# A change to a kernel

A Trainium2 kernel in Tile. Each change is traced through the code before it is run; then its result is given, and at the end why.

## The kernel

This version passes the check below. Parts that the changes do not touch are left out, as marked.

~~~python
import math
from contextlib import ExitStack
import concourse.bass as bass
import concourse.tile as tile
from concourse import mybir
from concourse.masks import make_identity
from concourse._compat import with_exitstack
F32 = mybir.dt.float32
F16 = mybir.dt.float16
BF16 = mybir.dt.bfloat16
I32 = mybir.dt.int32
AF = mybir.ActivationFunctionType
ALU = mybir.AluOpType
AX = mybir.AxisListType
PSUM = bass.MemoryType.PSUM
P = 128
PACK = 8
BITS = 4
MAXQ = 15
EPS = 1e-5
CB = 512
@with_exitstack
def general_block(
    ctx: ExitStack, tc, x, wqkv, bqkv, wo, bo, g_qw, g_sc, g_qz, g_idx, u_qw, u_sc, u_qz, u_idx,
    d_qw, d_sc, d_qz, d_idx, out, xt, ident,
):
    nc = tc.nc
    B, S, H = x.shape
    D = wo.shape[0]
    INTER = g_qw.shape[1]
    NTOK = B * S
    TB = 512
    NB = NTOK // TB
    TPB = TB // P
    KC = H // P
    FC = (INTER + P - 1) // P
    NCB = (INTER + CB - 1) // CB
    FPB = CB // P
    QT = S // P
    BPS = S // TB
    ISD = 1.0 / math.sqrt(D)
    def fw(fc):
        return min(P, INTER - fc * P)
    of = out.flatten_outer_dims()
    const = ctx.enter_context(tc.tile_pool(name="g_const", bufs=1))
    xnp = ctx.enter_context(tc.tile_pool(name="g_xnp", bufs=2))
    small = ctx.enter_context(tc.tile_pool(name="g_small", bufs=4))
    ps_mm = ctx.enter_context(tc.tile_pool(name="g_ps_mm", bufs=2, space=PSUM))
    ps_acc = ctx.enter_context(tc.tile_pool(name="g_ps_acc", bufs=2, space=PSUM))
    ps_tr = ctx.enter_context(tc.tile_pool(name="g_ps_tr", bufs=2, space=PSUM))
    wg = {}
    wu = {}
    for n in range(NCB):
        w = min(CB, INTER - n * CB)
        for kc in range(KC):
            wg[kc, n] = const.tile([P, w], F32, tag=f"wg{kc}_{n}", name=f"wg{kc}_{n}")
            wu[kc, n] = const.tile([P, w], F32, tag=f"wu{kc}_{n}", name=f"wu{kc}_{n}")
    wd = [const.tile([P, H], F32, tag=f"wd{fc}", name=f"wd{fc}") for fc in range(FC)]
    hG = [
        const.tile([P, min(4, FC - 4 * g), TB], F32, tag=f"hG{g}", name=f"hG{g}") for g in range((FC + 3) // 4)
    ]
    hT = [hG[fc // 4][:, fc % 4, :] for fc in range(FC)]
    wqkv_sb = const.tile([P, KC, 3 * D], F32, tag="wqkv", name="wqkv_sb")
    wo_sb = const.tile([P, H], F32, tag="wo", name="wo_sb")
    bo_sb = const.tile([P, H], F32, tag="bo", name="bo_sb")
    bqk_sb = const.tile([P, 2], F32, tag="bqk", name="bqk_sb")
    bv_sb = const.tile([P, D], F32, tag="bv", name="bv_sb")
    def norm_t(blk):
        mv = small.tile([P, TPB, 2], F32, tag="mv", name=f"mv_{blk}")
        for i in range(TPB):
            st = small.tile([P, 6], F32, tag="st", name=f"st_{blk}_{i}")
            nc.vector.bn_stats(st, xt[blk * TPB + i])
            nc.vector.bn_aggr(mv[:, i, :], st)
        ve = small.tile([P, TPB], F32, tag="ve", name=f"ve_{blk}")
        nc.vector.tensor_scalar(ve, mv[:, :, 1], EPS, None, ALU.add)
        sd = small.tile([P, TPB], F32, tag="sd", name=f"sd_{blk}")
        nc.scalar.activation(sd, ve, AF.Sqrt)
        r0 = small.tile([P, TPB], F32, tag="r0", name=f"r0_{blk}")
        nc.vector.reciprocal(r0, sd)
        t = small.tile([P, TPB], F32, tag="t", name=f"t_{blk}")
        nc.vector.tensor_mul(t, r0, r0)
        nc.vector.tensor_mul(t, t, ve)
        nc.vector.tensor_scalar(t, t, -0.5, 1.5, ALU.mult, ALU.add)
        r = small.tile([P, TPB], F32, tag="r", name=f"r_{blk}")
        nc.vector.tensor_mul(r, r0, t)
        xnT = xnp.tile([P, KC, TB], F32, tag="xnT", name=f"xnT_{blk}")
        for i in range(TPB):
            xn = xnp.tile([P, H], F32, tag="xn", name=f"xn_{blk}_{i}")
            nc.vector.tensor_scalar(
                xn, xt[blk * TPB + i], mv[:, i, 0:1], r[:, i : i + 1], ALU.subtract, ALU.mult
            )
            pt = ps_tr.tile([P, KC, P], F32, tag="tr", name=f"pt_{blk}_{i}")
            for kc in range(KC):
                nc.tensor.transpose(pt[:, kc, :], xn[:, kc * P : (kc + 1) * P], ident)
            nc.vector.tensor_copy(xnT[:, :, i * P : (i + 1) * P], pt)
        return xnT
    def gate_up(blk, xnT, dq=None):
        for fc in range(FC):
            w = fw(fc)
            n, c = fc // FPB, (fc % FPB) * P
            gu = ps_mm.tile([P, 2 * TB], F32, tag="mm", name=f"gu_{blk}_{fc}")
# ... lines 102 to 112 left out
            sg = xnp.tile([P, TB], F32, tag="sg", name=f"sg_{blk}_{fc}")
            nc.scalar.activation(sg[:w], gu[:w, 0:TB], AF.Silu)
            nc.vector.tensor_mul(hT[fc][:w], sg[:w], gu[:w, TB : 2 * TB])
    def down(blk, store):
        for i in range(TPB):
            t = blk * TPB + i
            po = ps_acc.tile([P, H], F32, tag="acc", name=f"po_{blk}_{i}")
# ... lines 120 to 131 left out
    GW = {"g": (0, g_sc, g_qz, g_idx), "u": (32, u_sc, u_qz, u_idx), "d": (64, d_sc, d_qz, d_idx)}
    NG = {k: v[1].shape[0] for k, v in GW.items()}
    NP = 64 + NG["d"]
    with tc.tile_pool(name="g_dqc", bufs=1) as dqc, tc.tile_pool(name="g_dqp", bufs=2) as dqp:
        s_all = dqc.tile([NP, INTER], F32, tag="s_all", name="s_all")
        z_all = dqc.tile([NP, INTER], BF16, tag="z_all", name="z_all")
        oh = dqc.tile([NP, INTER], F32, tag="oh", name="oh")
        ohb = dqc.tile([NP, INTER], BF16, tag="ohb", name="ohb")
        sh = dqc.tile([P, 1], I32, tag="sh", name="sh")
        with tc.tile_pool(name="g_prep", bufs=1) as prep:
            qz = prep.tile([NP, INTER // PACK], I32, tag="qz", name="qz")
            idx = prep.tile([NP, INTER], I32, tag="idx", name="idx")
            neg = prep.tile([NP, INTER], F32, tag="neg", name="neg")
            gno = prep.tile([NP, 1], I32, tag="gno", name="gno")
            gnf = prep.tile([NP, 1], F32, tag="gnf", name="gnf")
            ng = prep.tile([NP, 1], F32, tag="ng", name="ng")
            ng1 = prep.tile([NP, 1], F32, tag="ng1", name="ng1")
# ... lines 149 to 154 left out
            for p0, sc, zz, ix in GW.values():
                G, K = sc.shape[0], ix.shape[0]
# ... lines 157 to 176 left out
        def dequant(which, kc, c0, dest):
# ... lines 178 to 183 left out
            raw = dqp.tile([P, CB], I32, tag="raw", name=f"raw_{nm}", bufs=2)
# ... lines 185 to 190 left out
            q = dqp.tile([P, CB], I32, tag="q", name=f"q_{nm}", bufs=1)
# ... lines 192 to 194 left out
            ps = ps_tr.tile([P, CB], F32, tag="tr", name=f"ps_{nm}")
            pz = ps_acc.tile([P, CB], F32, tag="acc", name=f"pz_{nm}")
# ... lines 197 to 203 left out
            qd = dqp.tile([P, CB], F32, tag="qd", name=f"qd_{nm}", bufs=1)
            nc.vector.tensor_tensor(qd[:rows, :w], q[:rows, :w], pz[:rows, :w], ALU.subtract)
            nc.vector.tensor_tensor(dest[:rows], qd[:rows, :w], ps[:rows, :w], ALU.mult)
        def col_block(n):
            return [
                lambda which=which, kc=kc, wt=wt: dequant(which, kc, n * CB, wt[kc, n])
                for which, wt in (("g", wg), ("u", wu))
                for kc in range(KC)
            ]
# ... lines 213 to 221 left out
        for fc in range(FC):
            slots.setdefault(2 * fc + 1, []).append(lambda fc=fc: dequant("d", fc, 0, wd[fc]))
        def dq_slot(fc, half):
            for work in slots.get(2 * fc + half, []):
                work()
# ... lines 227 to 242 left out
    with tc.tile_pool(name="g_att", bufs=1) as att, tc.tile_pool(name="g_attp", bufs=2) as attp:
        for b in range(B):
            b0 = b * BPS
            qT, kT, v = [], [], []
            for j in range(BPS):
                xa = att_x[b0 + j]
                for nm, col, dst in (("q", 0, qT), ("k", 1, kT)):
                    pq = ps_acc.tile([P, TB], F32, tag="acc", name=f"p{nm}_{b}_{j}")
# ... lines 251 to 258 left out
                    tt = att.tile([P, TB], F32, tag=f"{nm}{j}", name=f"{nm}T_{b}_{j}")
                    nc.vector.tensor_scalar(tt, pq, bqk_sb[:, col : col + 1], None, ALU.add)
                    dst.append(tt)
                pv = ps_acc.tile([P, TPB, D], F32, tag="acc", name=f"pv_{b}_{j}")
# ... lines 263 to 271 left out
                vt = att.tile([P, TPB, D], F32, tag=f"v{j}", name=f"v_{b}_{j}")
# ... lines 273 to 275 left out
            def scores(i):
                sc = ps_mm.tile([P, S], F32, tag="mm", name=f"sc_{b}_{i}")
# ... lines 278 to 282 left out
                mx = small.tile([P, 1], F32, tag="mx", name=f"mx_{b}_{i}")
                nc.vector.tensor_reduce(mx, sc, AX.X, ALU.max)
                nmx = small.tile([P, 1], F32, tag="nmx", name=f"nmx_{b}_{i}")
                nc.vector.tensor_scalar(nmx, mx, -ISD, None, ALU.mult)
                pr = attp.tile([P, S], F32, tag="pr", name=f"pr_{b}_{i}")
                sm = small.tile([P, 1], F32, tag="sm", name=f"sm_{b}_{i}")
                nc.scalar.activation(pr, sc, AF.Exp, bias=nmx, scale=ISD, accum_out=sm)
                rs = small.tile([P, 1], F32, tag="rs", name=f"rs_{b}_{i}", bufs=QT)
# ... lines 291 to 294 left out
            def probs_t(i, pr):
                c = (i % TPB) * P
                for g in range(QT // 4):
                    pt = ps_tr.tile([P, 4, P], F32, tag="tr", name=f"ppt_{b}_{i}_{g}")
                    for kk in range(4):
                        kt = 4 * g + kk
                        nc.tensor.transpose(pt[:, kk, :], pr[:, kt * P : (kt + 1) * P], ident)
                    if g % 2:
                        nc.scalar.copy(hG[g][:, :, c : c + P], pt)
                    else:
                        nc.vector.tensor_copy(hG[g][:, :, c : c + P], pt)
            def attend(j, rss):
                po = ps_acc.tile([P, TB], F32, tag="acc", name=f"pav_{b}_{j}")
# ... lines 308 to 315 left out
                oT = attp.tile([P, TB], F32, tag="oT", name=f"oT_{b}_{j}")
                nc.vector.tensor_copy(oT, po)
                for i in range(TPB):
                    t = b * QT + j * TPB + i
                    pw = ps_acc.tile([P, H], F32, tag="acc", name=f"pw_{b}_{j}_{i}")
# ... lines 321 to 341 left out
SMIN, SMAX = 2.0**-14, 2.0**-6
XS = 2.0**10
HS = 2.0
QS = 2.0**4
WS = 2.0**10
OS = 2.0**-24
LNP = 14 * math.log(2.0)
class Fast:
    def __init__(self, tc, ins, out):
        self.tc, self.nc = tc, tc.nc
        (self.x, self.wqkv, self.bqkv, self.wo, self.bo, self.g_qw, self.g_sc, self.g_qz, self.g_idx,
         self.u_qw, self.u_sc, self.u_qz, self.u_idx, self.d_qw, self.d_sc, self.d_qz, self.d_idx) = ins
        self.out = out
        self.B, self.S, self.H = self.x.shape
        self.D = self.wo.shape[0]
        self.INTER = self.g_qw.shape[1]
        self.NTOK = self.B * self.S
        self.KC = self.H // P
        self.FC = (self.INTER + P - 1) // P
        self.GD = self.d_sc.shape[0]
        self.NU = self.NTOK // 512
        self.blocks = [(0, 128), (128, 128), (256, 256), (512, 512), (1024, self.INTER - 1024)]
    def hold(self, ins, anchor):
        if anchor is not None:
            self.tc.add_manual_dep(
                ins.ins, anchor.ins.name,
                mybir.DependencyInfo(mybir.DependencyClass.NoSync, mybir.DependencyReason.DATA),
                reason="order of issue",
            )
        return ins
    def fw(self, fc):
        return min(P, self.INTER - fc * P)
    def load_x(self, p, anchor=None):
        xf = self.x.flatten_outer_dims()
        ins = self.nc.sync.dma_start(
            self.xp[p], xf[2 * p * P : 2 * (p + 1) * P, :].rearrange("(t p) c -> p t c", p=P)
        )
        self.hold(ins, anchor)
    def before(self, const, ctx):
        nc, tc = self.nc, self.tc
        KC, FC, H, INTER, GD = self.KC, self.FC, self.H, self.INTER, self.GD
        FCP = FC * P
        xf = self.x.flatten_outer_dims()
        pre = ctx.enter_context(tc.tile_pool(name="pre", bufs=1))
        pps = ctx.enter_context(tc.tile_pool(name="pre_ps", bufs=1, space=PSUM))
        self.xp = [const.tile([P, 2, H], F32, tag=f"x{i}", name=f"x{i}") for i in range(self.NTOK // P // 2)]
        self.xt = [self.xp[i // 2][:, i % 2, :] for i in range(self.NTOK // P)]
        for i in range(4):
            eng = nc.sync if i % 2 == 0 else nc.scalar
            eng.dma_start(self.xt[i], xf[i * P : (i + 1) * P, :])
        flat = lambda s: s.rearrange("g c -> (g c)").rearrange("(p j) -> p j", p=P)
        ga = pre.tile([P, 2, KC], I32, name="ga")
        gd = pre.tile([32, INTER // 32], I32, name="gd")
        nc.gpsimd.dma_start(ga[:, 0, :], self.g_idx.rearrange("(p j) -> p j", p=P))
        nc.gpsimd.dma_start(ga[:, 1, :], self.u_idx.rearrange("(p j) -> p j", p=P))
        nc.gpsimd.dma_start(gd, self.d_idx.rearrange("(p j) -> p j", p=32))
        sc = pre.tile([P, 2, KC * INTER // P], F32, name="sc")
        nc.sync.dma_start(sc[:, 0, :], flat(self.g_sc))
        nc.sync.dma_start(sc[:, 1, :], flat(self.u_sc))
        nr = (GD - 1) * H // P
        self.sd = const.tile([P, 2, nr], F32, tag="sd", name="sd")
        for j in range(2):
            nc.sync.dma_start(self.sd[:, j, :], flat(self.d_sc[j : GD - 1 + j, :]))
        NP = 64 + GD
        self.gw = {"g": (0, KC), "u": (32, KC), "d": (64, GD)}
        self.raw0 = self.xp[7].bitcast(I32)
        self.s_all = [self.xp[5].rearrange("p t c -> p (t c)"), self.xp[6].rearrange("p t c -> p (t c)")]
        cut = self.s_all[0].shape[1]
        nc.vector.memset(self.s_all[1][:, INTER - cut : FCP - cut], SMAX)
        for kc in range(KC):
            self.load_raw([("g", kc, 0), ("u", kc, 0)], P, self.raw0[:, :, kc * P : (kc + 1) * P])
            if kc == 1:
                for k, s in (("g", self.g_sc), ("u", self.u_sc)):
                    p0, G = self.gw[k]
                    nc.sync.dma_start(self.s_all[0][p0 : p0 + G, :], s[:, :cut])
                    nc.sync.dma_start(self.s_all[1][p0 : p0 + G, : INTER - cut], s[:, cut:])
        self.ident = const.tile([P, P], F32, tag="ident", name="ident")
        make_identity(nc, self.ident)
        self.sh = const.tile([P, 1], I32, tag="sh", name="sh")
        nc.gpsimd.iota(self.sh, pattern=[[0, 1]], base=0, channel_multiplier=1)
        nc.vector.tensor_scalar(self.sh, self.sh, PACK - 1, 2, ALU.bitwise_and, ALU.logical_shift_left)
        self.qz = const.tile([NP, INTER // PACK], I32, tag="qz", name="qz")
        nc.vector.memset(self.qz, 0)
        for k, z in (("g", self.g_qz), ("u", self.u_qz), ("d", self.d_qz)):
            p0, G = self.gw[k]
            nc.gpsimd.dma_start(self.qz[p0 : p0 + G, : z.shape[1]], z)
        pl = pre.tile([P, 1], F32, name="pl")
        nc.vector.memset(pl, 0.0)
        nc.scalar.activation(pl, pl, AF.Silu)
        ea = pre.tile([P, 2, KC], I32, name="ea")
        ed = pre.tile([32, INTER // 32], I32, name="ed")
        nc.gpsimd.iota(ea, pattern=[[0, 2], [1, KC]], base=0, channel_multiplier=KC)
        nc.gpsimd.iota(ed, pattern=[[1, INTER // 32]], base=0, channel_multiplier=INTER // 32)
        nc.vector.tensor_scalar(ea, ea, 7, None, ALU.logical_shift_right)
        nc.vector.tensor_scalar(ed, ed, 7, None, ALU.logical_shift_right)
        bad = pre.tile([P, 6], F32, name="bad")
        nea = pre.tile([P, 2, KC], F32, name="nea")
        ned = pre.tile([32, INTER // 32], F32, name="ned")
        nc.vector.memset(bad, 0.0)
        nc.vector.tensor_tensor(nea, ga, ea, ALU.not_equal)
        nc.vector.tensor_tensor(ned, gd, ed, ALU.not_equal)
        nc.vector.tensor_reduce(bad[:, 0:1], nea, AX.XY, ALU.max)
        nc.vector.tensor_reduce(bad[:32, 1:2], ned, AX.X, ALU.max)
        lim = pre.tile([P, 4], F32, name="lim")
        for j, sv in enumerate((sc.rearrange("p j r -> p (j r)"), self.sd.rearrange("p j r -> p (j r)"))):
            sq = pre.tile([P, sv.shape[1]], F32, name=f"sq{j}")
            nc.vector.tensor_tensor(sq, sv, sv, ALU.mult)
            nc.vector.tensor_reduce(lim[:, j : j + 1], sq, AX.X, ALU.min)
            nc.vector.tensor_reduce(lim[:, 2 + j : 3 + j], sq, AX.X, ALU.max)
        nc.vector.tensor_scalar(bad[:, 2:4], lim[:, 0:2], SMIN * SMIN, None, ALU.is_lt)
        nc.vector.tensor_scalar(bad[:, 4:6], lim[:, 2:4], SMAX * SMAX, None, ALU.is_gt)
        b1 = pre.tile([P, 1], F32, name="b1")
        nc.vector.tensor_reduce(b1, bad, AX.X, ALU.max)
        ones = pre.tile([P, 1], F32, name="ones")
        nc.gpsimd.memset(ones, 1.0)
        pf = pps.tile([1, 1], F32, name="pf")
        nc.tensor.matmul(pf, b1, ones, start=True, stop=True)
        self.flag = const.tile([1, 1], I32, tag="flag", name="flag")
        nc.vector.tensor_copy(self.flag, pf)
        self.small = const
        self.mv0, self.y0 = self.norm_stats(0, "f0")
    def start(self, pool):
        nc = self.nc
        KC, FC, H, INTER, GD = self.KC, self.FC, self.H, self.INTER, self.GD
        mv, y = self.mv0, self.y0
        z, sel = self.zeros(pool)
        nb = pool.tile([P, 4], F32, name="nb")
        nc.vector.scalar_tensor_tensor(nb, mv[:, :, 0], -1.0, y, ALU.mult, ALU.mult)
        tr = [self.ps.tile([P, 512], F32, tag="gu", name=f"tr{kc}", bufs=4) for kc in range(KC)]
        for i in range(4):
            xn = self.ln.tile([P, H], F32, tag="xn", name=f"xn0_{i}")
            if i % 2:
                nc.vector.tensor_scalar(
                    xn, self.xt[i], mv[:, i, 0:1], y[:, i : i + 1], ALU.subtract, ALU.mult
                )
            else:
                nc.scalar.activation(
                    xn, self.xt[i], AF.Identity, bias=nb[:, i : i + 1], scale=y[:, i : i + 1]
                )
            for kc in range(KC):
                nc.tensor.transpose(
                    tr[kc][:, i * P : (i + 1) * P], xn[:, kc * P : (kc + 1) * P], self.ident
                )
        for kc in range(KC):
            nc.scalar.copy(self.xT0[:, kc, :], tr[kc])
            nc.vector.tensor_tensor(self.xT0[:, KC + kc, :], tr[kc], self.xT0[:, kc, :], ALU.subtract)
        pz = self.ps.tile([P, 2, 512], F32, tag="d", name="pz")
        for kc in range(KC):
            c = slice(kc * P, (kc + 1) * P)
            for j, p0 in enumerate((0, 32)):
                nc.tensor.matmul(
                    pz[:, j, c], sel[p0 : p0 + KC, kc, :], z[p0 : p0 + KC, 0:P],
                    start=(kc == 0), stop=True, skip_group_check=True,
                )
            q = pool.tile([P, 2, P], I32, tag="q", name=f"q0_{kc}", bufs=2)
            nc.vector.tensor_scalar(
                q, self.raw0[:, :, c], self.sh, MAXQ, ALU.logical_shift_right, ALU.bitwise_and
            )
            nc.vector.tensor_tensor(self.iw[kc, 0], q, pz[:, :, c], ALU.subtract)
        pst = self.ps.tile([P, 2, 512], F32, tag="d", name="pst")
        sT = pool.tile([P, 2, FC, KC], F32, name="sT")
        for h, p0 in ((0, 0), (1, 32)):
            for fc in range(FC):
                s, c = self.s_all[fc // 8], fc % 8 * P
                nc.tensor.transpose(
                    pst[:, h, fc * KC : (fc + 1) * KC], s[p0 : p0 + KC, c : c + P],
                    self.ident[p0 : p0 + KC, p0 : p0 + KC],
                )
            nc.vector.tensor_copy(
                sT[:, h], pst[:, h, 0 : FC * KC].rearrange("p (f k) -> p f k", k=KC)
            )
        nc.vector.reciprocal(self.rho, sT[:, :, :, 1:KC])
        nc.vector.tensor_tensor(self.rho, self.rho, sT[:, :, :, 0 : KC - 1], ALU.mult)
        nc.vector.tensor_scalar(self.sF[:, 0, :], sT[:, 0, :, KC - 1], 1.0 / XS, None, ALU.mult)
        nc.vector.tensor_scalar(self.sF[:, 1, :], sT[:, 1, :, KC - 1], HS / XS, None, ALU.mult)
        nr = (GD - 1) * H // P
        rr = pool.tile([P, nr], F32, name="rr")
        nc.vector.reciprocal(rr, self.sd[:, 1, :])
        nc.vector.tensor_tensor(rr, rr, self.sd[:, 0, :], ALU.mult)
        nc.sync.dma_start(self.rd_d, rr)
    def norm_stats(self, u, tag):
        nc = self.nc
        mv = self.small.tile([P, 4, 2], F32, tag="mv", name=f"mv_{tag}")
        for i in range(4):
            st = self.small.tile([P, 6], F32, tag="st", name=f"st_{tag}_{i}", bufs=2)
            nc.vector.bn_stats(st, self.xt[4 * u + i])
            nc.vector.bn_aggr(mv[:, i, :], st)
        ve = self.small.tile([P, 4], F32, tag="ve", name=f"ve_{tag}")
        nc.vector.tensor_scalar(ve, mv[:, :, 1], EPS, None, ALU.add)
        y = self.small.tile([P, 4], F32, tag="y", name=f"y_{tag}")
        yi = self.small.tile([P, 4], I32, tag="yi", name=f"yi_{tag}")
        t = self.small.tile([P, 4], F32, tag="t", name=f"t_{tag}")
        nc.vector.tensor_scalar(yi, ve.bitcast(I32), 1, None, ALU.logical_shift_right)
        nc.vector.tensor_scalar(y.bitcast(I32), yi, -1.0, float(0x5F3759DF), ALU.mult, ALU.add)
        nc.vector.tensor_scalar(ve, ve, -0.5, None, ALU.mult)
        for n in range(3):
            nc.vector.tensor_tensor(t, y, y, ALU.mult)
            nc.vector.tensor_tensor(t, t, ve, ALU.mult)
            nc.vector.scalar_tensor_tensor(y, t, 1.5, y, ALU.add, ALU.mult)
        nc.vector.tensor_scalar(y, y, XS, None, ALU.mult)
        return mv, y
    def norm_t(self, u, tag, xT):
        nc = self.nc
        mv, y = self.norm_stats(u, tag)
        for i in range(4):
            xn = self.ln.tile([P, self.H], F32, tag="xn", name=f"xn_{tag}_{i}")
            nc.vector.tensor_scalar(
                xn, self.xt[4 * u + i], mv[:, i, 0:1], y[:, i : i + 1], ALU.subtract, ALU.mult
            )
            hl = self.ln.tile([P, 2, self.H], F16, tag="hl", name=f"hl_{tag}_{i}")
            nc.scalar.copy(hl[:, 0, :], xn)
            nc.gpsimd.tensor_tensor(hl[:, 1, :], xn, hl[:, 0, :], ALU.subtract)
            nc.sync.dma_start(
                xT[:, :, i * P : (i + 1) * P], hl.rearrange("p a c -> p (a c)"), transpose=True
            )
    def zeros(self, pool):
        nc = self.nc
        KC, INTER, GD = self.KC, self.INTER, self.GD
        NP, W = 64 + GD, INTER // PACK
        z = pool.tile([NP, INTER], F16, name="z")
        zw = z.rearrange("g (c j) -> g j c", j=PACK)
        h = W // 2
        for c0 in (0, h):
            zi = self.f4.tile([NP, PACK, h], I32, tag="f4", name=f"zi_{c0}")
            for j in range(PACK):
                nc.vector.tensor_scalar(
                    zi[:, j, :], self.qz[:, c0 : c0 + h], BITS * j, MAXQ,
                    ALU.logical_shift_right, ALU.bitwise_and,
                )
            nc.scalar.activation(zw[:, :, c0 : c0 + h], zi, AF.Copy, bias=1.0)
        sel = pool.tile([32 + KC, KC, P], F16, name="sel")
        for k in ("g", "u"):
            p0, G = self.gw[k]
            nc.scalar.copy(
                sel[p0 : p0 + G],
                self.ident[p0 : p0 + G, p0 : p0 + G].unsqueeze(2).to_broadcast([G, G, P]),
            )
            nc.sync.dma_start(self.z_gu["gu".index(k)], z[p0 : p0 + G, :])
        p0, G = self.gw["d"]
        nc.sync.dma_start(self.z_d, z[p0 : p0 + G, : self.H])
        return z, sel
    def load_raw(self, parts, w, raw):
        nc = self.nc
        for j, (k, kc, c0) in enumerate(parts):
            qw = {"g": self.g_qw, "u": self.u_qw, "d": self.d_qw}[k]
            ncol = qw.shape[1]
            rows = min(P, qw.shape[0] * PACK - kc * P)
            nc.sync.dma_start(
                raw[:rows, j, :w],
                bass.AP(
                    tensor=qw.tensor,
                    offset=qw.offset + kc * (P // PACK) * ncol + c0,
                    ap=[[ncol, rows // PACK], [0, PACK], [1, w]],
                ),
            )
    def unpack(self, parts, w, dest, pool):
# ... lines 598 to 600 left out
        k, kc, c0 = parts[0]
        rows = min(P, {"d": self.INTER}.get(k, self.H) - kc * P)
        raw = pool.tile([P, 2, CB], I32, tag="raw", name=f"raw_{nm}", bufs=3)
        z = pool.tile([P, 2, CB], F16, tag="zb", name=f"zb_{nm}", bufs=3)
# ... lines 605 to 611 left out
        q = pool.tile([P, 2, CB], I32, tag="q", name=f"q_{nm}", bufs=2)
        q16 = pool.tile([P, 2, CB], F16, tag="q16", name=f"q16_{nm}", bufs=2)
        nc.vector.tensor_scalar(
            q[:rows, :n, :w], raw[:rows, :n, :w], self.sh[:rows], MAXQ,
            ALU.logical_shift_right, ALU.bitwise_and,
        )
        nc.scalar.copy(q16[:rows, :n, :w], q[:rows, :n, :w])
        return nc.vector.tensor_tensor(
            dest[:rows], q16[:rows, :n, :w], z[:rows, :n, :w], ALU.subtract
        )
    def after(self, ctx):
        nc, tc = self.nc, self.tc
        KC, FC, H, INTER, GD, D = self.KC, self.FC, self.H, self.INTER, self.GD, self.D
        base = ctx.enter_context(tc.tile_pool(name="base", bufs=1))
        self.small = ctx.enter_context(tc.tile_pool(name="small", bufs=2))
        self.ln = ctx.enter_context(tc.tile_pool(name="ln", bufs=2))
        self.ff = ctx.enter_context(tc.tile_pool(name="ff", bufs=3))
        self.f4 = ctx.enter_context(tc.tile_pool(name="f4", bufs=2))
        self.xTp = ctx.enter_context(tc.tile_pool(name="xTp", bufs=2))
        self.qkp = ctx.enter_context(tc.tile_pool(name="qkp", bufs=3))
        self.ps = ctx.enter_context(tc.tile_pool(name="ps", bufs=2, space=PSUM))
        NU = self.NU
        self.wq = base.tile([P, 2, KC, 3 * D], F16, tag="wq", name="wq")
        self.woh = base.tile([P, 2, H], F16, tag="woh", name="woh")
        self.bo_sb = base.tile([P, H], F32, tag="bo", name="bo_sb")
        self.bqk = base.tile([P, 2], F32, tag="bqk", name="bqk")
        self.bv = base.tile([P, D], F32, tag="bv", name="bv")
        self.scl = base.tile([P, 1], F32, tag="scl", name="scl")
        self.gam = base.tile([P, 1], F32, tag="gam", name="gam")
        self.sd9 = base.tile([P, H], F32, tag="sd9", name="sd9")
        iwd2 = [
            base.tile([P, min(2, FC - f), H], F16, tag=f"iwd{f}", name=f"iwd{f}")
# ... lines 644 to 647 left out
        self.iw = {}
        for n, (c0, w) in reversed(list(enumerate(self.blocks))):
            for kc in range(KC):
                self.iw[kc, n] = base.tile([P, 2, w], F16, tag=f"iw{kc}_{n}", name=f"iw{kc}_{n}")
        self.rho = base.tile([P, 2, FC, KC - 1], F32, tag="rho", name="rho")
        self.sF = base.tile([P, 2, FC], F32, tag="sF", name="sF")
        self.xT0 = base.tile([P, 2 * KC, 512], F16, tag="xT0", name="xT0")
        self.z_gu = self.dram.tile([2, KC, INTER], F16, name="z_gu")
        self.z_d = self.dram.tile([GD, H], F16, name="z_d")
        self.rd_d = self.dram.tile([P, (GD - 1) * H // P], F32, name="rd_d")
        self.rd = base.tile([P, GD - 1, H], F32, tag="rd", name="rd")
        xT = {("f", 0): self.xT0}
        def norm(k, u, t=None):
            t = t if t is not None else self.xTp.tile([P, 2 * KC, 512], F16, tag="xT", name=f"xT_{k}{u}")
            self.norm_t(u, f"{k}{u}", t)
            xT[k, u] = t
        rd_row = self.rd_d.rearrange("p j -> (p j)")
        def load_rd(g):
            nc.sync.dma_start(
                self.rd[:, g : g + 3, :].rearrange("p g c -> p (g c)"),
                rd_row[g * H : (g + 3) * H].partition_broadcast(P),
            )
        with tc.tile_pool(name="dq", bufs=1, side="right") as dq:
            self.start(dq)
            def dq_block(n):
                c0, w = self.blocks[n]
                for kc in range(KC):
                    self.last = self.unpack([("g", kc, c0), ("u", kc, c0)], w, self.iw[kc, n], dq)
            def dq_down(f):
                self.unpack([("d", fc, 0) for fc in range(f, min(f + 2, FC))], H, self.iwd2[f // 2], dq)
            def hook0(fc):
# ... lines 679 to 683 left out
                if fc == 1:
                    self.load_x(2, self.last)
                    self.load_x(3, self.last)
                    self.hold(
                        nc.sync.dma_start(self.sd9, self.d_sc[GD - 1, :].partition_broadcast(P)), self.last
                    )
                    nc.vector.tensor_scalar(self.sd9, self.sd9, 0.5 / HS, None, ALU.mult)
                if fc % 2 == 0 and fc + 2 < FC:
                    dq_down(fc + 2)
                if fc in (1, 4):
                    load_rd(fc + 2)
                if fc in (0, 1, 4):
                    dq_block({0: 2, 1: 3, 4: 4}[fc])
            self.ffn(0, xT["f", 0], "a", hook0)
            norm("f", 1)
        with tc.tile_pool(name="wp", bufs=1, side="right") as wp:
            self.load_x(4, self.last)
            self.load_x(5, self.last)
            self.load_x(6, self.last)
            self.load_x(7, self.last)
            wts = self.weights(wp)
            self.ffn(1, xT["f", 1], "a", lambda fc: next(wts) if fc in (1, 5, 7) else None)
            norm("f", 2)
        with tc.tile_pool(name="att", bufs=2, side="right") as self.att:
            self.ffn(2, xT["f", 2], "a")
            norm("f", 3)
            self.ffn(3, xT["f", 3], "a")
            norm("a", 0)
            self.qkv(0, xT["a", 0])
            norm("a", 1, self.xT0)
            self.qkv(1, xT["a", 1])
            norm("a", 2)
            S, A = self.scores, self.attend
# ... lines 717 to 741 left out
    def ffn(self, u, xT, ph, hook=None):
        nc = self.nc
        KC, FC, H, GD = self.KC, self.FC, self.H, self.GD
        pd = []
        for p in range(2):
            pd.append(self.ps.tile([P, 2, H], F32, tag="d", name=f"pd_{ph}{u}_{p}"))
        for fc in range(FC):
# ... lines 749 to 752 left out
            gu = [self.ps.tile([P, 512], F32, tag="gu", name=f"gu{h}_{nm}", bufs=4) for h in range(2)]
# ... lines 754 to 770 left out
            sg = self.ff.tile([P, 512], F32, tag="sg", name=f"sg_{nm}")
# ... lines 772 to 775 left out
            hh = self.ff.tile([P, 2, 512], F16, tag="hh", name=f"hh_{nm}")
# ... lines 777 to 797 left out
        of = self.out.flatten_outer_dims()
        for p in range(2):
            y = self.f4.tile([P, 2, H], F32, tag="f4", name=f"y_{ph}{u}_{p}")
# ... lines 801 to 807 left out
    def weights(self, wp):
        nc, tc = self.nc, self.tc
        KC, H, D = self.KC, self.H, self.D
# ... lines 811 to 813 left out
        w32 = wp.tile([P, KC, 3 * D], F32, name="w32")
        wo32 = wp.tile([P, H], F32, name="wo32")
        self.hold(nc.sync.dma_start(w32, self.wqkv.rearrange("(kc p) f -> p kc f", p=P)), self.last)
        self.hold(nc.sync.dma_start(wo32, self.wo), self.last)
        b3 = wp.tile([P, 3], F32, name="b3")
        self.hold(nc.sync.dma_start(b3, self.bqkv.rearrange("(t p) -> p t", p=P)), self.last)
        wf = w32.rearrange("p k f -> p (k f)")
        mm = wp.tile([P, 6], F32, name="mm")
# ... lines 822 to 828 left out
        mn = wp.tile([P, 6], F32, name="mn")
        nc.vector.tensor_scalar(mn, mm, -1.0, None, ALU.mult)
        nc.vector.tensor_tensor(mm, mm, mn, ALU.max)
        m2 = wp.tile([P, 2], F32, name="m2")
# ... lines 833 to 835 left out
        pm = self.ps.tile([P, 512], F32, tag="gu", name="pm", bufs=4)
        nc.tensor.transpose(pm[:2, 0:P], m2, self.ident)
        m1 = wp.tile([2, 1], F32, name="m1")
        nc.vector.tensor_reduce(m1, pm[:2, 0:P], AX.X, ALU.max)
        nc.vector.tensor_scalar(m1, m1, 2.0**-40, 2.0**40, ALU.max, ALU.min)
        pw = wp.tile([2, 2], F32, name="pw")
# ... lines 842 to 847 left out
        dg = wp.tile([2, 2, 2], F32, name="dg")
        for j in range(2):
            nc.vector.tensor_scalar(dg[:, j, :], self.ident[:2, :2], pw[:, j : j + 1], None, ALU.mult)
        on2 = wp.tile([2, P], F32, name="on2")
        nc.vector.memset(on2, 1.0)
        yield
        pn = self.ps.tile([P, 512], F32, tag="gu", name="pn", bufs=4)
        nc.tensor.matmul(pn[:, 0:4], on2, dg.rearrange("p a b -> p (a b)"), start=True, stop=True)
        ms = wp.tile([P, 4], F32, name="ms")
        nc.vector.tensor_copy(ms, pn[:, 0:4])
        inv = wp.tile([P, 2], F32, name="inv")
# ... lines 859 to 875 left out
    PARTS = ((0, 0), (0, 1), (1, 0))
    def qkv(self, u, xa):
        nc = self.nc
        KC, D = self.KC, self.D
        sq = QS / (XS * WS)
        qk = self.qkp.tile([P, 2, 2, 512], F16, tag="qk", name=f"qk_{u}")
        vv = self.qkp.tile([P, 2, 4, D], F16, tag="vv", name=f"vv_{u}", bufs=4)
# ... lines 883 to 885 left out
        for c in range(2):
            pq = self.ps.tile([P, 512], F32, tag="gu", name=f"pq_{u}_{c}", bufs=4)
# ... lines 888 to 896 left out
            t = self.ff.tile([P, 512], F32, tag="sg", name=f"tq_{u}_{c}")
# ... lines 898 to 900 left out
        pv = self.ps.tile([P, 4, D], F32, tag="gu", name=f"pv_{u}", bufs=4)
# ... lines 902 to 911 left out
        t = self.ff.tile([P, 4, D], F32, tag="sg", name=f"tv_{u}")
# ... lines 913 to 920 left out
    def scores(self, b, p):
        nc = self.nc
        S, QT = self.S, self.S // P
        pT = self.att.tile([P, 2 * QT, 2 * P], F16, tag="pT", name=f"pT_{b}_{p}", bufs=3)
# ... lines 925 to 927 left out
        for t in range(2):
            i = 2 * p + t
            qu = self.qk[2 * b + i // 4]
            sc = self.ps.tile([P, 2, 512], F32, tag="d", name=f"sc_{b}_{i}")
# ... lines 932 to 942 left out
            mx = self.small.tile([P, 1], F32, tag="mx", name=f"mx_{b}_{i}")
            nc.vector.tensor_reduce(mx, scf, AX.X, ALU.max)
            nmx = self.small.tile([P, 1], F32, tag="nmx", name=f"nmx_{b}_{i}")
            nc.vector.tensor_scalar(nmx, mx, self.scl, -1.0, ALU.mult, ALU.mult)
            nc.vector.tensor_scalar(nmx, nmx, LNP, None, ALU.add)
            pr = self.f4.tile([P, S], F32, tag="f4", name=f"pr_{b}_{i}")
            sm = self.small.tile([P, 1], F32, tag="sm", name=f"sm_{b}_{i}")
            nc.scalar.activation(pr, scf, AF.Exp, bias=nmx, scale=self.scl, accum_out=sm)
            rs = self.small.tile([P, 1], F32, tag="rs", name=f"rs_{b}_{i}", bufs=QT)
# ... lines 952 to 954 left out
            ph = self.att.tile([P, 2, S], F16, tag="ph", name=f"ph_{b}_{i}", bufs=2)
# ... lines 956 to 958 left out
    def attend(self, b, p):
        nc = self.nc
        QT = self.S // P
        pT = self.pT[b, p]
        po = self.ps.tile([P, 2 * P], F32, tag="gu", name=f"po_{b}_{p}", bufs=4)
# ... lines 964 to 972 left out
        oh = self.ff.tile([P, 2, 2 * P], F16, bufs=2, tag="oh", name=f"oh_{b}_{p}")
        nc.scalar.activation(oh[:, 0, :], po, AF.Copy, scale=OS)
        nc.vector.scalar_tensor_tensor(oh[:, 1, :], po, OS, oh[:, 0, :], ALU.mult, ALU.subtract)
        for t in range(2):
            i = 2 * p + t
            pw = self.ps.tile([P, self.H], F32, tag="gu", name=f"pw_{b}_{i}", bufs=4)
# ... lines 979 to 988 left out
def macaron_block(tc, *args):
    nc = tc.nc
    ins, out = args[:-1], args[-1]
    with tc.tile_pool(name="const", bufs=1) as const, tc.tile_pool(
        name="dram", bufs=1, space=bass.MemoryType.DRAM
    ) as dram:
        fast = Fast(tc, ins, out)
        fast.dram = dram
        with ExitStack() as ctx:
            fast.before(const, ctx)
        bad = nc.values_load(fast.flag, min_val=0, max_val=P)
        with tc.If(bad == 0) as cmp:
            with ExitStack() as ctx:
                fast.after(ctx)
        with cmp.Else():
            for p in range(2, len(fast.xp)):
                fast.load_x(p)
            general_block(tc, *args, fast.xt, fast.ident)
_INS = [
# ... lines 1008 to 1012 left out
_OUTS = [((2, 1024, 512), "float32")]
def kernel(**inputs):
    import numpy as _np
    import concourse.bacc as _bacc
    import concourse.tile as _tile
# ... lines 1018 to 1020 left out
    arrays, args = {}, []
    for name in _INS:
        a = _np.ascontiguousarray(inputs[name])
        arrays[f"in_{name}_dram"] = a
        args.append(nc.dram_tensor(f"in_{name}_dram", a.shape, _mybir.dt.from_np(a.dtype), kind="ExternalInput").ap())
    for i, (shape, dtype) in enumerate(_OUTS):
        dt = _mybir.dt.from_np(_np.dtype(dtype))
        args.append(nc.dram_tensor(f"out_{i}_dram", shape, dt, kind="ExternalOutput").ap())
# ... lines 1029 to 1034 left out
~~~

## The check

Each version is built for the chip and then run in the instruction-level simulator with its race detector on. The run must end, and the outputs must be finite and agree with the reference within bounds. A version can fail by a data race, a semaphore race, a deadlock, NaN or inf, wrong values, a read of memory that it has not written, or a refusal by the build. The simulator fills memory that was never written with NaN and refuses most reads of bytes that still belong to an earlier tile. Tile gives a tile its slot at its first write; tiles of one tag take their slots in the order in which the code first writes them, while other ready work may be reordered; a deadlock over slots is found when the kernel is built.

## Change 1, to the kernel above

~~~diff
--- before.py
+++ after.py
@@ -360,7 +360,7 @@
         self.FC = (self.INTER + P - 1) // P
         self.GD = self.d_sc.shape[0]
         self.NU = self.NTOK // 512
-        self.blocks = [(0, 128), (128, 128), (256, 256), (512, 512), (1024, self.INTER - 1024)]
+        self.blocks = [(0, 256), (256, 256), (512, 512), (1024, self.INTER - 1024)]
     def hold(self, ins, anchor):
         if anchor is not None:
             self.tc.add_manual_dep(
@@ -377,44 +377,34 @@
             self.xp[p], xf[2 * p * P : 2 * (p + 1) * P, :].rearrange("(t p) c -> p t c", p=P)
         )
         self.hold(ins, anchor)
-    def before(self, const, ctx):
+    def before(self, const):
         nc, tc = self.nc, self.tc
         KC, FC, H, INTER, GD = self.KC, self.FC, self.H, self.INTER, self.GD
         FCP = FC * P
         xf = self.x.flatten_outer_dims()
-        pre = ctx.enter_context(tc.tile_pool(name="pre", bufs=1))
-        pps = ctx.enter_context(tc.tile_pool(name="pre_ps", bufs=1, space=PSUM))
         self.xp = [const.tile([P, 2, H], F32, tag=f"x{i}", name=f"x{i}") for i in range(self.NTOK // P // 2)]
         self.xt = [self.xp[i // 2][:, i % 2, :] for i in range(self.NTOK // P)]
         for i in range(4):
             eng = nc.sync if i % 2 == 0 else nc.scalar
             eng.dma_start(self.xt[i], xf[i * P : (i + 1) * P, :])
-        flat = lambda s: s.rearrange("g c -> (g c)").rearrange("(p j) -> p j", p=P)
-        ga = pre.tile([P, 2, KC], I32, name="ga")
-        gd = pre.tile([32, INTER // 32], I32, name="gd")
-        nc.gpsimd.dma_start(ga[:, 0, :], self.g_idx.rearrange("(p j) -> p j", p=P))
-        nc.gpsimd.dma_start(ga[:, 1, :], self.u_idx.rearrange("(p j) -> p j", p=P))
-        nc.gpsimd.dma_start(gd, self.d_idx.rearrange("(p j) -> p j", p=32))
-        sc = pre.tile([P, 2, KC * INTER // P], F32, name="sc")
-        nc.sync.dma_start(sc[:, 0, :], flat(self.g_sc))
-        nc.sync.dma_start(sc[:, 1, :], flat(self.u_sc))
+        NP = 64 + GD
+        self.gw = {"g": (0, KC), "u": (32, KC), "d": (64, GD)}
+        W0 = self.blocks[0][1]
+        self.raw0 = [self.xp[6 + kc // 2].bitcast(I32)[:, :, kc % 2 * W0 : (kc % 2 + 1) * W0] for kc in range(KC)]
+        self.s_all = [self.xp[4].rearrange("p t c -> p (t c)"), self.xp[5].rearrange("p t c -> p (t c)")]
+        cut = self.s_all[0].shape[1]
+        nc.vector.memset(self.s_all[1][:, INTER - cut : FCP - cut], SMAX)
         nr = (GD - 1) * H // P
         self.sd = const.tile([P, 2, nr], F32, tag="sd", name="sd")
-        for j in range(2):
-            nc.sync.dma_start(self.sd[:, j, :], flat(self.d_sc[j : GD - 1 + j, :]))
-        NP = 64 + GD
-        self.gw = {"g": (0, KC), "u": (32, KC), "d": (64, GD)}
-        self.raw0 = self.xp[7].bitcast(I32)
-        self.s_all = [self.xp[5].rearrange("p t c -> p (t c)"), self.xp[6].rearrange("p t c -> p (t c)")]
-        cut = self.s_all[0].shape[1]
-        nc.vector.memset(self.s_all[1][:, INTER - cut : FCP - cut], SMAX)
         for kc in range(KC):
-            self.load_raw([("g", kc, 0), ("u", kc, 0)], P, self.raw0[:, :, kc * P : (kc + 1) * P])
+            self.load_raw([("g", kc, 0), ("u", kc, 0)], W0, self.raw0[kc])
             if kc == 1:
                 for k, s in (("g", self.g_sc), ("u", self.u_sc)):
                     p0, G = self.gw[k]
                     nc.sync.dma_start(self.s_all[0][p0 : p0 + G, :], s[:, :cut])
                     nc.sync.dma_start(self.s_all[1][p0 : p0 + G, : INTER - cut], s[:, cut:])
+        for j in range(2):
+            nc.sync.dma_start(self.sd[:, j, :], self.flat(self.d_sc[j : GD - 1 + j, :]))
         self.ident = const.tile([P, P], F32, tag="ident", name="ident")
         make_identity(nc, self.ident)
         self.sh = const.tile([P, 1], I32, tag="sh", name="sh")
@@ -425,9 +415,23 @@
         for k, z in (("g", self.g_qz), ("u", self.u_qz), ("d", self.d_qz)):
             p0, G = self.gw[k]
             nc.gpsimd.dma_start(self.qz[p0 : p0 + G, : z.shape[1]], z)
-        pl = pre.tile([P, 1], F32, name="pl")
+        pl = const.tile([P, 1], F32, tag="pl", name="pl")
         nc.vector.memset(pl, 0.0)
         nc.scalar.activation(pl, pl, AF.Silu)
+        self.mv0, self.y0 = self.norm_stats(0, "f0")
+    def flat(self, s):
+        return s.rearrange("g c -> (g c)").rearrange("(p j) -> p j", p=P)
+    def check(self, pre):
+        nc = self.nc
+        KC, INTER = self.KC, self.INTER
+        ga = pre.tile([P, 2, KC], I32, name="ga")
+        gd = pre.tile([32, INTER // 32], I32, name="gd")
+        nc.gpsimd.dma_start(ga[:, 0, :], self.g_idx.rearrange("(p j) -> p j", p=P))
+        nc.gpsimd.dma_start(ga[:, 1, :], self.u_idx.rearrange("(p j) -> p j", p=P))
+        nc.gpsimd.dma_start(gd, self.d_idx.rearrange("(p j) -> p j", p=32))
+        sc = pre.tile([P, 2, KC * INTER // P], F32, name="sc")
+        nc.sync.dma_start(sc[:, 0, :], self.flat(self.g_sc))
+        nc.sync.dma_start(sc[:, 1, :], self.flat(self.u_sc))
         ea = pre.tile([P, 2, KC], I32, name="ea")
         ed = pre.tile([32, INTER // 32], I32, name="ed")
         nc.gpsimd.iota(ea, pattern=[[0, 2], [1, KC]], base=0, channel_multiplier=KC)
@@ -454,20 +458,17 @@
         nc.vector.tensor_reduce(b1, bad, AX.X, ALU.max)
         ones = pre.tile([P, 1], F32, name="ones")
         nc.gpsimd.memset(ones, 1.0)
-        pf = pps.tile([1, 1], F32, name="pf")
-        nc.tensor.matmul(pf, b1, ones, start=True, stop=True)
-        self.flag = const.tile([1, 1], I32, tag="flag", name="flag")
-        nc.vector.tensor_copy(self.flag, pf)
-        self.small = const
-        self.mv0, self.y0 = self.norm_stats(0, "f0")
+        pf = self.ps.tile([P, 512], F32, tag="gu", name="pf", bufs=4)
+        nc.tensor.matmul(pf[:1, :1], b1, ones, start=True, stop=True)
+        nc.vector.tensor_copy(self.flag, pf[:1, :1])
     def start(self, pool):
         nc = self.nc
         KC, FC, H, INTER, GD = self.KC, self.FC, self.H, self.INTER, self.GD
         mv, y = self.mv0, self.y0
         z, sel = self.zeros(pool)
+        y0 = self.last_y
         nb = pool.tile([P, 4], F32, name="nb")
         nc.vector.scalar_tensor_tensor(nb, mv[:, :, 0], -1.0, y, ALU.mult, ALU.mult)
-        tr = [self.ps.tile([P, 512], F32, tag="gu", name=f"tr{kc}", bufs=4) for kc in range(KC)]
         for i in range(4):
             xn = self.ln.tile([P, H], F32, tag="xn", name=f"xn0_{i}")
             if i % 2:
@@ -478,37 +479,43 @@
                 nc.scalar.activation(
                     xn, self.xt[i], AF.Identity, bias=nb[:, i : i + 1], scale=y[:, i : i + 1]
                 )
+            tr = self.ps.tile([P, KC, P], F32, tag="gu", name=f"tr{i}", bufs=4)
             for kc in range(KC):
-                nc.tensor.transpose(
-                    tr[kc][:, i * P : (i + 1) * P], xn[:, kc * P : (kc + 1) * P], self.ident
+                nc.tensor.transpose(tr[:, kc, :], xn[:, kc * P : (kc + 1) * P], self.ident)
+            hi = self.xT0[:, 0:KC, i * P : (i + 1) * P]
+            nc.scalar.copy(hi, tr)
+            nc.vector.tensor_tensor(self.xT0[:, KC:, i * P : (i + 1) * P], tr, hi, ALU.subtract)
+        W0 = self.blocks[0][1]
+        for p in range(KC // 2):
+            pz = self.ps.tile([P, 2, 2, W0], F32, tag="d", name=f"pz{p}")
+            for kc in (2 * p, 2 * p + 1):
+                for j, p0 in enumerate((0, 32)):
+                    nc.tensor.matmul(
+                        pz[:, kc % 2, j, :], sel[p0 : p0 + KC, kc, :], z[p0 : p0 + KC, 0:W0],
+                        start=(j == 0), stop=True, skip_group_check=True,
+                    )
+                q = pool.tile([P, 2, W0], I32, tag="q", name=f"q0_{kc}", bufs=2)
+                self.hold(
+                    nc.vector.tensor_scalar(
+                        q, self.raw0[kc], self.sh, MAXQ, ALU.logical_shift_right, ALU.bitwise_and
+                    ),
+                    y0,
                 )
-        for kc in range(KC):
-            nc.scalar.copy(self.xT0[:, kc, :], tr[kc])
-            nc.vector.tensor_tensor(self.xT0[:, KC + kc, :], tr[kc], self.xT0[:, kc, :], ALU.subtract)
-        pz = self.ps.tile([P, 2, 512], F32, tag="d", name="pz")
-        for kc in range(KC):
-            c = slice(kc * P, (kc + 1) * P)
-            for j, p0 in enumerate((0, 32)):
-                nc.tensor.matmul(
-                    pz[:, j, c], sel[p0 : p0 + KC, kc, :], z[p0 : p0 + KC, 0:P],
-                    start=(kc == 0), stop=True, skip_group_check=True,
-                )
-            q = pool.tile([P, 2, P], I32, tag="q", name=f"q0_{kc}", bufs=2)
-            nc.vector.tensor_scalar(
-                q, self.raw0[:, :, c], self.sh, MAXQ, ALU.logical_shift_right, ALU.bitwise_and
-            )
-            nc.vector.tensor_tensor(self.iw[kc, 0], q, pz[:, :, c], ALU.subtract)
-        pst = self.ps.tile([P, 2, 512], F32, tag="d", name="pst")
+                for c in (slice(0, P), slice(P, W0)):
+                    nc.vector.tensor_tensor(
+                        self.iw[kc, 0][:, :, c], q[:, :, c], pz[:, kc % 2, :, c], ALU.subtract
+                    )
+        pst = self.ps.tile([P, 512], F32, tag="gu", name="pst", bufs=4)
         sT = pool.tile([P, 2, FC, KC], F32, name="sT")
         for h, p0 in ((0, 0), (1, 32)):
             for fc in range(FC):
                 s, c = self.s_all[fc // 8], fc % 8 * P
                 nc.tensor.transpose(
-                    pst[:, h, fc * KC : (fc + 1) * KC], s[p0 : p0 + KC, c : c + P],
+                    pst[:, (h * FC + fc) * KC : (h * FC + fc + 1) * KC], s[p0 : p0 + KC, c : c + P],
                     self.ident[p0 : p0 + KC, p0 : p0 + KC],
                 )
             nc.vector.tensor_copy(
-                sT[:, h], pst[:, h, 0 : FC * KC].rearrange("p (f k) -> p f k", k=KC)
+                sT[:, h], pst[:, h * FC * KC : (h + 1) * FC * KC].rearrange("p (f k) -> p f k", k=KC)
             )
         nc.vector.reciprocal(self.rho, sT[:, :, :, 1:KC])
         nc.vector.tensor_tensor(self.rho, self.rho, sT[:, :, :, 0 : KC - 1], ALU.mult)
@@ -516,7 +523,7 @@
         nc.vector.tensor_scalar(self.sF[:, 1, :], sT[:, 1, :, KC - 1], HS / XS, None, ALU.mult)
         nr = (GD - 1) * H // P
         rr = pool.tile([P, nr], F32, name="rr")
-        nc.vector.reciprocal(rr, self.sd[:, 1, :])
+        self.hold(nc.vector.reciprocal(rr, self.sd[:, 1, :]), y0)
         nc.vector.tensor_tensor(rr, rr, self.sd[:, 0, :], ALU.mult)
         nc.sync.dma_start(self.rd_d, rr)
     def norm_stats(self, u, tag):
@@ -527,7 +534,7 @@
             nc.vector.bn_stats(st, self.xt[4 * u + i])
             nc.vector.bn_aggr(mv[:, i, :], st)
         ve = self.small.tile([P, 4], F32, tag="ve", name=f"ve_{tag}")
-        nc.vector.tensor_scalar(ve, mv[:, :, 1], EPS, None, ALU.add)
+        nc.vector.tensor_scalar(ve, mv[:, :, 1], EPS, 1.0 / (XS * XS), ALU.add, ALU.mult)
         y = self.small.tile([P, 4], F32, tag="y", name=f"y_{tag}")
         yi = self.small.tile([P, 4], I32, tag="yi", name=f"yi_{tag}")
         t = self.small.tile([P, 4], F32, tag="t", name=f"t_{tag}")
@@ -537,8 +544,7 @@
         for n in range(3):
             nc.vector.tensor_tensor(t, y, y, ALU.mult)
             nc.vector.tensor_tensor(t, t, ve, ALU.mult)
-            nc.vector.scalar_tensor_tensor(y, t, 1.5, y, ALU.add, ALU.mult)
-        nc.vector.tensor_scalar(y, y, XS, None, ALU.mult)
+            self.last_y = nc.vector.scalar_tensor_tensor(y, t, 1.5, y, ALU.add, ALU.mult)
         return mv, y
     def norm_t(self, u, tag, xT):
         nc = self.nc
@@ -619,10 +625,11 @@
         return nc.vector.tensor_tensor(
             dest[:rows], q16[:rows, :n, :w], z[:rows, :n, :w], ALU.subtract
         )
-    def after(self, ctx):
+    def run(self, const, ctx):
         nc, tc = self.nc, self.tc
         KC, FC, H, INTER, GD, D = self.KC, self.FC, self.H, self.INTER, self.GD, self.D
         base = ctx.enter_context(tc.tile_pool(name="base", bufs=1))
+        self.flag = const.tile([1, 1], I32, tag="flag", name="flag")
         self.small = ctx.enter_context(tc.tile_pool(name="small", bufs=2))
         self.ln = ctx.enter_context(tc.tile_pool(name="ln", bufs=2))
         self.ff = ctx.enter_context(tc.tile_pool(name="ff", bufs=3))
@@ -631,6 +638,7 @@
         self.qkp = ctx.enter_context(tc.tile_pool(name="qkp", bufs=3))
         self.ps = ctx.enter_context(tc.tile_pool(name="ps", bufs=2, space=PSUM))
         NU = self.NU
+        self.before(base)
         self.wq = base.tile([P, 2, KC, 3 * D], F16, tag="wq", name="wq")
         self.woh = base.tile([P, 2, H], F16, tag="woh", name="woh")
         self.bo_sb = base.tile([P, H], F32, tag="bo", name="bo_sb")
@@ -692,8 +700,8 @@
                     dq_down(fc + 2)
                 if fc in (1, 4):
                     load_rd(fc + 2)
-                if fc in (0, 1, 4):
-                    dq_block({0: 2, 1: 3, 4: 4}[fc])
+                if fc in (1, 4):
+                    dq_block({1: 2, 4: 3}[fc])
             self.ffn(0, xT["f", 0], "a", hook0)
             norm("f", 1)
         with tc.tile_pool(name="wp", bufs=1, side="right") as wp:
@@ -702,7 +710,12 @@
             self.load_x(6, self.last)
             self.load_x(7, self.last)
             wts = self.weights(wp)
-            self.ffn(1, xT["f", 1], "a", lambda fc: next(wts) if fc in (1, 5, 7) else None)
+            def hook1(fc):
+                if fc in (1, 5, 7):
+                    next(wts)
+                if fc == 9:
+                    self.check(wp)
+            self.ffn(1, xT["f", 1], "a", hook1)
             norm("f", 2)
         with tc.tile_pool(name="att", bufs=2, side="right") as self.att:
             self.ffn(2, xT["f", 2], "a")
@@ -995,15 +1008,16 @@
         fast = Fast(tc, ins, out)
         fast.dram = dram
         with ExitStack() as ctx:
-            fast.before(const, ctx)
+            fast.run(const, ctx)
         bad = nc.values_load(fast.flag, min_val=0, max_val=P)
-        with tc.If(bad == 0) as cmp:
-            with ExitStack() as ctx:
-                fast.after(ctx)
-        with cmp.Else():
-            for p in range(2, len(fast.xp)):
-                fast.load_x(p)
-            general_block(tc, *args, fast.xt, fast.ident)
+        with tc.If(bad > 0), tc.tile_pool(name="gen", bufs=1) as gen:
+            xf = ins[0].flatten_outer_dims()
+            xt = [gen.tile([P, fast.H], F32, tag=f"x{i}", name=f"gx{i}") for i in range(fast.NTOK // P)]
+            for i, t in enumerate(xt):
+                nc.sync.dma_start(t, xf[i * P : (i + 1) * P, :])
+            ident = gen.tile([P, P], F32, tag="ident", name="gident")
+            make_identity(nc, ident)
+            general_block(tc, *args, xt, ident)
 _INS = [
     "L0_attn_x", "L0_attn_Wqkv", "L0_attn_bqkv", "L0_attn_Wo", "L0_attn_bo",
     "L0_ffn_gate_qweight", "L0_ffn_gate_scales", "L0_ffn_gate_qzeros", "L0_ffn_gate_g_idx",
~~~

### Trace

1. Hunks in order.
- `blocks`: five become four, (0,256), (256,256), (512,512), (1024, INTER-1024); shapes of `iw[kc, n]` follow.
- `before`: pools `pre`, `pre_ps` go; `raw0` becomes four views of `xp[6]`, `xp[7]`, width W0 = 256; `s_all` moves to `xp[4]`, `xp[5]`; the `sd` loads move down.
- `pl` moves pool; `norm_stats(0, "f0")` ends `before`; index and scale tests become `check`.
- `pf` becomes a tag `gu` tile; `self.small = const` goes.
- `start`: `tr` is one [P, KC, P] tile per i; `pz` becomes two [P, 2, 2, W0] tiles of tag `d` with `start=(j == 0)`; `pst` becomes one `gu` tile; `hold` on `y0`.
- `norm_stats`: XS folded into `ve`; `last_y` recorded.
- `after` becomes `run`: `flag` in `const`, `before(base)` called inside.
- `hook0`: blocks 2 and 3 at fc 1 and 4. `hook1`: `check(wp)` at fc 9.
- `macaron_block`: fast path always runs; the general path sits under `bad > 0` with pool `gen`.

2. Constants. The output is (2, 1024, 512), so H = 512, KC = 4, NTOK = 2048, eight `xp` tiles of [128, 2, 512]. INTER is not printed; `fc // 8` over two `s_all` views bounds FC at 16.

3. Is `raw0` written before it is read? kc=0: `xp[6][:, :, 0:256]`; kc=1: `xp[6][:, :, 256:512]`; kc=2 and 3: the same halves of `xp[7]`. `load_raw(..., W0, self.raw0[kc])` writes `raw[:128, j, :256]` for j = 0, 1, and `start` reads `self.raw0[kc]` whole. `s_all` takes `xp[4]`, `xp[5]`, disjoint from these. Tokens arrive later by `load_x(4..7)` into the same tiles, so each load is a tracked write after the reads in `start`. `load_x(2)`, `load_x(3)` touch neither view. No stale read.

4. The statistics. `ve = (var + EPS) * 2^-20`, so its inverse root is 2^10 times the old one, which equals the removed multiply by XS. In the seed, the bits of `ve` drop by 20 << 23, `yi` by 10 << 23, and `y` rises by ten exponent steps, so the relative seed error is unchanged. `mv0`, `y0` now live in `small` with bufs=2; their readers are all in `start`, ahead of `norm("f", 1)` taking the second slot. `self.small` is set before `self.before(base)`. `y0 = self.last_y` is the last Newton step, earlier in code than both held vector instructions, so no cycle arises.

5. `tr`. [128, 4, 128] fp32 is 2048 bytes, one bank; four tiles, four `gu` slots. The transposes use all 128 partitions. `nc.scalar.copy(hi, tr)` writes `xT0[:, 0:4, i*128:(i+1)*128]`; the subtract reads `tr` and `hi`, so it follows the copy through `hi`, and ScalarE and VectorE are never on the bank together. One PSUM input only. Over i = 0..3 all of `xT0` is covered, in the old layout.

6. `pz` banks. [128, 2, 2, 256] fp32 is 4096 bytes, two banks. `pz[:, kc % 2, j, :]` starts at byte (kc%2)*2048 + j*1024.
- p=0, kc=0: j=0 bytes 0..1023, j=1 bytes 1024..2047, both bank 0.
- kc=1: bytes 2048..3071 and 3072..4095, both bank 1.
- p=1, kc=2 and 3: the same in the second `d` slot.
In the old tile [P, 2, 512], j selected the bank: 0 for j=0, 1 for j=1.

7. Do the written-bits hold? j=0 has start and clears its whole bank; j=1 has none, finds columns 256..511 clear and overwrites. The Trainium skill, PSUM — Partial Sum Buffer, gives this as a working idiom for disjoint columns. In sequence the values are right, and the two subtracts cover columns 0:128 and 128:256 of `iw[kc, 0]`.

8. Can the two matmuls of one kc be on the bank together? The operands are `sel[p0 : p0 + KC, kc, :]` and `z[p0 : p0 + KC, 0:W0]` with p0 = 0 then 32, so K = 4. The Trainium skill, TensorE: Matmul & The Clock Gate, takes the row tile from the operands' start partition and states that small-K matmuls in distinct row groups run concurrently, a few ns apart in start; in-order start and end does not exclude overlap. The outputs span all 128 partitions, so every quadrant is shared. The Trainium skill, PSUM — Partial Sum Buffer, states that different row tiles may not access one bank at once, that software must synchronise them, and that the collision was measured at four or more fp32 columns; here there are 256. What stands between them? The `for j, p0` loop holds only the matmul; `q` and the subtracts come after both. j=1 writes other bytes than j=0 and reads nothing that j=0 makes. Both read `sel` and `z`, complete from `zeros`, whose writes to rows 32..35 are the only inputs j=1 has apart. Between two TensorE instructions Tile gives queue order only, with no wait for completion. Nothing orders j=1 behind the completion of j=0: a bank conflict, first at kc=0 in `pz0`, repeated for all four kc.

9. `pst`. Now one bank for h=0 (rows 0..3) and h=1 (rows 32..35), again two row tiles. Columns run to 2*FC*4, at most 128 of 512. Here `nc.vector.tensor_copy(sT[:, 0], pst[...])` stands between: it waits for the h=0 transposes, and the h=1 transposes, same bank and another engine, are serialised behind it. That chain keeps the row tiles apart.

10. PSUM and slots. `gu` 4 banks plus `d` 2×2 banks is 8; `pre_ps` is gone. `pz0`, `pz1` take both `d` slots and are released by their subtracts before the `pd` tiles of `ffn`. `pf` has one matmul and one copy, neither waiting on `ffn` work, so its slot returns; its place among the `gu` tiles depends on the hook call in `ffn`, which is left out. The general path opens its PSUM pools after `ctx` closes.

11. Blocks against use. Block 2 (columns 512..1023) is first needed at fc 4 and unpacked at fc 1; block 3 is needed at fc 8 and unpacked at fc 4. Block 1 (fc 2, 3) rests on the left-out head of `hook0`.

12. `check` and the tail. `check` reads `self.sd` in `base`, written in `before`; its tiles are under about 2 KiB per partition in `wp`, and the SBUF total cannot be formed. `flag` is in `const`, written at fc 9 of `ffn(1)`, ahead of `values_load`. `gen` reloads x, 32 KiB, replacing the freed `xp`; its stores rewrite `out` only when `bad > 0`.

13. Weighing. Layouts, scaling, written-bits and slots close. One fault stands: step 8, two matmuls from row tiles 0 and 32 into one bank of `pz` with no wait between them, on every kc, met early in `start`. The unformed SBUF total and the unseen unpack of block 1 are only possibilities. The forecast is a PSUM bank conflict, reported as a data race.

Verdict before the run: it fails with a data race (chance of passing: 14 in 100).

### Result

The version failed with a data race.

~~~text
PsumBankConflict: PSUM bank conflict (core 0): PE WRITE(pz0_264) and the earlier PE WRITE(pz0_264) both use PSUM bank 4, partitions 0-31, and nothing orders them: the earlier instruction is PE instruction #2 and engine PE is only synchronized with PE instructions through #0. PSUM collision: two Tensor Engine matmuls from different row tiles (stationary operands at SBUF partitions 0 and 32, tiling mode 32x128) write the same PSUM bank quadrant (partitions 0-127 and 0-127) without ordering. The PE array runs different row tiles of one tiling mode concurrently; on trn2 this is NRT error 1004 (PSUM_COLLISION) at 4 or more fp32 columns per matmul and silently wrong sums at 1-2 columns.
Prior Instruction I-265 :  PE Matmult wait:S[Activation_49]>=4 out=[dt.float32@pz0_264_set:[[1024, 128], [1, 256]]] in=[dt.float16@z_199_set:[[1376, 4], [1, 256]], dt.float16@sel_220_set:[[512, 4], [1, 128]]] start_tensor_calc=True stop_tensor_calc=True tile_size=(32, 128) tile_position=(0, 0) ldweights=False 
Current Instruction I-266 :  PE Matmult out=[dt.float32@pz0_264_set+256:[[1024, 128], [1, 256]]] in=[dt.float16@z_199_set+44032:[[1376, 4], [1, 256]], dt.float16@sel_220_set+16384:[[512, 4], [1, 128]]] start_tensor_calc=False stop_tensor_calc=True tile_size=(32, 128) tile_position=(32, 0) ldweights=False  update:S[PE_49]+=2
~~~

## Trying a fix

Step 8 found it. I-265 (tile_position (0, 0)) and I-266 (tile_position (32, 0), output at pz0 plus 256 elements) are j=0 and j=1 of kc=0, both in bank 4. The repair gives each row tile its own bank, as the old `pz` did; `pst` keeps its copy in between.

~~~diff
--- before.py
+++ after.py
@@ -492,6 +492,6 @@
                 for j, p0 in enumerate((0, 32)):
                     nc.tensor.matmul(
-                        pz[:, kc % 2, j, :], sel[p0 : p0 + KC, kc, :], z[p0 : p0 + KC, 0:W0],
-                        start=(j == 0), stop=True, skip_group_check=True,
+                        pz[:, j, kc % 2, :], sel[p0 : p0 + KC, kc, :], z[p0 : p0 + KC, 0:W0],
+                        start=(kc % 2 == 0), stop=True, skip_group_check=True,
                     )
                 q = pool.tile([P, 2, W0], I32, tag="q", name=f"q0_{kc}", bufs=2)
@@ -504,5 +504,5 @@
                 for c in (slice(0, P), slice(P, W0)):
                     nc.vector.tensor_tensor(
-                        self.iw[kc, 0][:, :, c], q[:, :, c], pz[:, kc % 2, :, c], ALU.subtract
+                        self.iw[kc, 0][:, :, c], q[:, :, c], pz[:, :, kc % 2, c], ALU.subtract
                     )
         pst = self.ps.tile([P, 512], F32, tag="gu", name="pst", bufs=4)
~~~

Now j selects the bank, so a bank of `pz` sees one row tile only. The even kc starts each bank; the odd kc writes the other 256 columns, whose bits are clear, and overwrites. The subtracts read the same j and kc values with j 512 elements apart. The tile stays 4096 bytes. The odd kc may wait for the even kc's subtracts, without a cycle. What remains is a fault further on: `pst` in one bank, `pf` among the `gu` tiles, or the SBUF total. Chance of passing: 86 in 100.

The patched version passed the check.

The run confirms that one row tile per bank of `pz` clears the conflict, and that `pst` in one bank and the rest of the change pass the check; the patched version was not run on a chip. The patch cures the fault. It gives up an overlap: the odd kc's matmuls share banks with the even kc's and wait for its subtracts. A wait between j=0 and j=1 would also serve, at the cost of their overlap.

## Why change 1 failed

The rule is in the Trainium skill, PSUM — Partial Sum Buffer: different row tiles may not write one bank × quadrant at once, and software must order them. In the passing kernel `pz[:, j, c]` of a `[P, 2, 512]` tile gave each row tile its own bank.

A chip run of the failing version would likely end with an error too, by that page's measurement of such collisions (not run on a chip).

The trace in hindsight. Steps 6 and 8 decided it, and both hold. The forecast named the fault and the class of the report.

No second fault was named, and the run of the patched version shows none. It keeps the one-bank `pst`, so step 9's conclusion stands in the simulator, and the SBUF total of step 12 and the unpack of block 1 raise no failure there. Steps 10 and 11 rested on left-out lines of `ffn` and `hook0` and said so.

To carry over. When the layout or index order of a PSUM tile changes and small-K matmuls read operands from different row groups (here start partitions 0 and 32), recompute the bank and the quadrants of each output. Two row tiles of one tiling mode that nothing orders must not write the same bank × quadrant, even on disjoint columns with correct start flags. Here every output spans all 128 partitions, so they need different banks.
